# A change to a kernel

A Trainium2 kernel in raw Bass. Each change is traced through the code before it is run; then its result is given, and at the end why.

## The inputs

From the reference program:

~~~python
kernel_name = 'mk_xattn_ffn_d1_seqx_r2_d8ec2c'
~~~

The reference program's inputs, by name, type and shape:

~~~text
x: float32 [8, 100, 512]
ctx_1024: float32 [8, 722, 512]
L0_xattn_in_proj_w: float32 [1536, 512]
L0_xattn_in_proj_b: float32 [1536]
L0_xattn_out_proj_w: float32 [512, 512]
L0_xattn_out_proj_b: float32 [512]
L0_xattn_wq: float32 [512, 512]
L0_xattn_bq: float32 [512]
L0_xattn_wk: float32 [512, 512]
L0_xattn_bk: float32 [512]
L0_xattn_wv: float32 [512, 512]
L0_xattn_bv: float32 [512]
L0_xattn_w1: float32 [2048, 512]
L0_xattn_b1: float32 [2048]
L0_xattn_w2: float32 [512, 2048]
L0_xattn_b2: float32 [512]
L0_xattn_g1: float32 [512]
L0_xattn_be1: float32 [512]
L0_xattn_g2: float32 [512]
L0_xattn_be2: float32 [512]
L0_xattn_g3: float32 [512]
L0_xattn_be3: float32 [512]
L0_ffn_Wg: float32 [512, 8]
L0_ffn_w1: float32 [512, 2048]
L0_ffn_w2: float32 [2048, 512]
~~~

## The kernel

This version passes the check below. Parts that the changes do not touch are left out, as marked.

~~~python
from contextlib import ExitStack
import concourse.bass as bass
from concourse import mybir
F32 = mybir.dt.float32
F32R = mybir.dt.float32r
ALU = mybir.AluOpType
ACT = mybir.ActivationFunctionType
AX = mybir.AxisListType
P = 128
B, T, D = 8, 100, 512
M = 722
FF = 2048
# ... lines 13 to 15 left out
HB = B // 2
KC = D // P
# ... lines 18 to 23 left out
TA = T // 16 * 16
# ... lines 25 to 28 left out
U_Q, U_K, U_VO, S_CQ, S_CK, U_A, U_CV = range(7)
U_F = 7
U_M = U_F + 2 * NF
NU = U_M + 2 * NF
LOADED = [n for n in range(NU) if n not in (U_VO, U_A)]
# ... lines 34 to 52 left out
SLOT = [{U_Q: 0, U_K: 1, U_VO: 3, S_CQ: 0, S_CK: 1, U_A: 0, U_CV: 1, U_F: 0, U_F + 1: 1}.get(
        n, [2, 0, 1][(n - U_F - 2) % 3]) for n in range(NU)]
BEFORE = {n: max((m for m in LAST if m < n and SLOT[m] == SLOT[n]), default=None) for n in range(NU)}
SPLIT_AT = {LAST[BEFORE[n]] + 1: n for n in LOADED[2:] if BEFORE[n] is not None and n not in (U_CV, U_F)}
SPLIT_AT.update({0: U_K, POS[U_A, 0]: U_CV})
assert len(SPLIT_AT) == len(LOADED) - 3
STRASSEN = (U_F + 2, U_F + 4, U_M + 2, U_M + 4, U_M + 6)
# ... lines 60 to 66 left out
BLOCKS_AT = {(U_F, 1): (U_F + 2, [[], [], [], [0, 1, 2, 3, 4]]), (U_F + 1, 1): (U_F + 2, [[5, 6], [], [], []]),
# ... lines 68 to 71 left out
SUMS_AT = {(U_F + 1, 1): (0, [[], [0], [1], [2, 3]]),
           (U_M + 1, 1): (1, [[0], [1], [2], [3]])}
HANDED = [(0, 0), (0, 1), (0, 2), (0, 3), (1, 2), (1, 3), (1, 0), (1, 1)]
WHOLE = [n for n in LOADED if n not in STRASSEN]
# ... lines 76 to 78 left out
POOL_UNITS = (U_Q, S_CQ, S_CK, U_CV, U_F, U_F + 1, U_F + 2, U_M, U_M + 1)
# ... lines 80 to 103 left out
def act_count(n, h, e):
    if n in STRASSEN:
        h, e = part_of(n, HANDED.index((h, e)))
    return sum(handed(m, p) for m, p in ORDER[:POS[n, h]] if act_writes(m)) + e + 1
def dve_count(n, h, e):
    if n in STRASSEN:
        h, e = part_of(n, HANDED.index((h, e)))
# ... lines 111 to 113 left out
def build(nc, x, ctxt, ctxn, wvo, wts, consts, g3, be3, out):
    with ExitStack() as ctx:
        def sem(name):
            return ctx.enter_context(nc.semaphore(name))
# ... lines 118 to 142 left out
        tok = sb("tok", "R3", 0, [T, B, D])
# ... lines 144 to 164 left out
        WH = [sb("WH%d" % i, r, o, [P, KC, D], F32R) for i, (r, o) in enumerate(wat)]
        WL = [sb("WL%d" % i, r, o + 8192, [P, KC, D], F32R) for i, (r, o) in enumerate(wat)]
        WR = sb("WR", "W", 32768, [P, KC, D])
# ... lines 168 to 193 left out
        gv = small("gv", [P, 2 * KC])
        qk = small("qk", [P, KC])
        qks = small("qks", [P, 1])
        ones1 = small("ones1", [P, 1])
        wgS = small("wgS", [P, KC, 2 * NE], F32R)
        vob = small("vob", [P, KC])
        bnst = small("bnst", [T, B, 6])
        mv = small("mv", [T, B, 2])
        veps = small("veps", [T, HB])
        rstd = small("rstd", [T, B])
        nmr = small("nmr", [T, B])
        nhalf = small("nhalf", [T, HB])
        smx = small("smx", [T, B])
        snb = small("snb", [T, B])
        ssum = small("ssum", [T, B])
        srec = small("srec", [T, B])
        cshift = small("cshift", [T, B])
        cscaled = small("cscaled", [T, B])
        gl, gtop, gexp = [sb(name, "R5", o, [T, B, NE]) for name, o in (("gl", 7296), ("gtop", 7552), ("gexp", 7808))]
# ... lines 213 to 219 stand in the diff
        w0_loaded = sem("w0_loaded")
        wk_loaded = sem("wk_loaded")
        consts_loaded = sem("consts_loaded")
        weights_loaded = sem("weights_loaded")
        ct_loaded = [[sem("ct_loaded%d%d" % (r, i)) for i in range(2)] for r in range(2)]
        cn_loaded = [sem("cn_loaded0"), sem("cn_loaded1"), sem("cn_loaded2")]
        cn1_loaded = sem("cn1_loaded")
        xres_loaded = sem("xres_loaded")
        gb_loaded = sem("gb_loaded")
        stored = sem("stored")
        tails_stored = sem("tails_stored")
        pool_init = sem("pool_init")
        pads_set = sem("pads_set")
        pool_step = sem("pool_step")
        rstd_ready = sem("rstd_ready")
        xres_ready = sem("xres_ready")
        w_high = sem("w_high")
# ... lines 237 to 242 stand in the diff
        o_low_pool = sem("o_low_pool")
        vo_made = sem("vo_made")
        vo_high, vo_low = sem("vo_high"), sem("vo_low")
        vo_bias, vob_ready = sem("vo_bias"), sem("vob_ready")
        ct_high, ct_low = sem("ct_high"), sem("ct_low")
        cn_high, cn_low = sem("cn_high"), sem("cn_low")
        cn_low_pool = sem("cn_low_pool")
        small_high, small_low = sem("small_high"), sem("small_low")
        gemm_done = sem("gemm_done")
        act_evac, dve_evac = sem("act_evac"), sem("dve_evac")
        dve_step = sem("dve_step")
        stats_ready = sem("stats_ready")
        nmr_ready = sem("nmr_ready")
        tok_ready = sem("tok_ready")
        to_tok = sem("to_tok")
        to_feat = sem("to_feat")
        x_affine = sem("x_affine")
        x_high, x_ready = sem("x_high"), sem("x_ready")
        s_scores, s_max, s_exp, s_norm = sem("s_scores"), sem("s_max"), sem("s_exp"), sem("s_norm")
# ... lines 262 to 296 left out
        def wait_ct_loaded(eng, b, i):
            r, n = ct_place(b)
            eng.wait_ge(ct_loaded[r][i], 16 * (n + 1))
        def in_cn1(b, i):
            return i == 0 and b >= 2 and b % 2 == 0
        def raw_cn(b, i):
            return cnR1[:, :, :] if in_cn1(b, i) else cnR[:, 2 * i:2 * i + 2, :]
        def wait_cn_loaded(eng, b, i):
            if in_cn1(b, i):
                eng.wait_ge(cn1_loaded, 16 * (b // 2))
            elif i == 0:
                eng.wait_ge(cn_loaded[0], 16 * ((b if b < 2 else (b + 1) // 2) + 1))
            else:
                eng.wait_ge(cn_loaded[i], (16 if i < 2 else 48) * (b + 1))
        def wait_w_low(eng, n, k):
            if n == U_VO:
                eng.wait_ge(vo_low, k + 1)
                return
            if n == U_A:
                eng.wait_ge(qk_low, k + 1)
                return
            here = n in POOL_UNITS
            before = KC * sum((m in POOL_UNITS) == here for m in WHOLE[:WHOLE.index(n)])
# ... lines 320 to 325 stand in the diff
            if n not in (U_Q, U_K):
                before -= KC // 2
            eng.wait_ge(w_low_pool if here else w_low, before + k + 1)
        def wait_cn_low(eng, b, i):
            if b >= 1 and i == 2:
                eng.wait_ge(cn_low_pool, b)
            else:
                eng.wait_ge(cn_low, i + 1 if b == 0 else 3 + 2 * (b - 1) + i + 1)
        def bank(n, h, e):
            return e % 2 if (n, h) == (U_CV, 0) else e
        def raw(ap):
            return ap.bitcast(F32)
        def blocks(n, i):
            if i >= 4:
                x = n == U_M + 6
                return [w[x][:, i - 4, :, :] for w in (WXH, WXL, WXS)]
            ks, es = [(0, 0), (2, 0), (2, D // 2), (0, D // 2)][i]
            return [w[SLOT[n]][:, ks:ks + 2, es:es + D // 2] for w in (WH, WL, WS)]
        def raw_block(ks, es):
            return WR[:, 2 * ks:2 * ks + 2, es * D // 2:(es + 1) * D // 2]
# ... lines 346 to 354 left out
        def wait_block_low(eng, n, i):
            if n == PARTED and i < 3:
                eng.wait_ge(block_low_pool, i + 1)
                return
            at = STRASSEN.index(n)
            on_pool = 3 if at >= STRASSEN.index(PARTED) else 0
            eng.wait_ge(block_low, 7 * at + i + 1 - on_pool)
# ... lines 362 to 364 left out
        operand[U_VO] = (QH, QL)
        operand[U_CV] = (AH, AL)
        for j in range(NF):
            operand[U_F + 2 * j + 1] = operand[U_M + 2 * j + 1] = (AH, AL)
        def wait_operand(eng, n, h, k):
            if n in (U_Q, U_K):
                eng.wait_ge(x_ready, KC * h + k + 1)
            elif n == U_VO:
                eng.wait_ge(s_att_low, KC * h + k + 1)
            elif n == U_A:
                eng.wait_ge(x_ready, 8 + KC * h + k + 1)
            elif n == U_CV:
                eng.wait_ge(c_attT_low, HB * (h + 1))
            elif n >= U_F and (n - U_F) % 2:
                eng.wait_ge(dve_evac, dve_count(n - 1, h, k))
            elif n < U_M:
                eng.wait_ge(x_ready, 16 + KC * h + k + 1)
            else:
                eng.wait_ge(x_ready, 24 + KC * h + k + 1)
# ... lines 384 to 392 stand in the diff
            def load_vo(k):
                sp.dma_start(VR[:, k, :], wvo[0, :, k, :]).then_inc(v_loaded[k], 16)
                sp.dma_start(OR[:, k, :], wvo[1, :, k, :]).then_inc(o_loaded[k], 16)
            load_vo(0)
# ... lines 397 to 410 stand in the diff
                i = LOADED.index(n)
                if n == S_CQ:
                    wait_w_low(sp, U_Q, KC - 1)
                    wait_w_low(sp, U_Q, KC // 2 - 1)
                elif LOADED[i - 1] in STRASSEN:
                    at = STRASSEN.index(LOADED[i - 1])
                    sp.wait_ge(block_sum, 4 * (at + 1))
                    wait_block_low(sp, LOADED[i - 1], 2)
                else:
                    wait_w_low(sp, LOADED[i - 1], KC - 1)
                if n == S_CK:
                    sp.wait_ge(u_q_ready, 1)
                elif n == U_CV:
                    sp.wait_ge(u_k_ready, 1)
                sp.dma_start(WR[:, :, :], wts[i]).then_inc(weights_loaded, 16)
            def load_ct(b):
                for i in range(2):
                    if b == 3:
                        sp.wait_ge(gemm_done, gemm_through(U_A))
                    elif b >= 1:
                        sp.wait_ge(ct_low, 2 * ct_prior(b) + i + 1)
# ... lines 432 to 442 stand in the diff
                        wait_cn_low(sp, b - 2, i)
                    elif b >= 1:
                        wait_cn_low(sp, b - 1, i)
                    if b == 0 and i == 2:
                        sp.wait_ge(pads_set, 1)
                    full = 2 if i < 2 else 1
                    sp.dma_start(raw_cn(b, i)[:, 0:full, :],
                                 ctxn[b, 2 * P * i:2 * P * i + full * P, :].rearrange("(c p) d -> p c d", p=P)
                                 ).then_inc(cn1_loaded if in_cn1(b, i) else cn_loaded[i], 16)
                    if i == 2:
                        rows = (MC - 1) * P
                        sp.dma_start(cnR[0:MLA, MC - 1, :], ctxn[b, rows:rows + MLA, :]).then_inc(cn_loaded[i], 16)
                        sp.dma_start(cnR[MLA:ML, MC - 1, :], ctxn[b, rows + MLA:M, :]).then_inc(cn_loaded[i], 16)
            load_ct(0)
            load_weights(S_CQ)
            load_cn(0)
            load_ct(1)
            load_weights(S_CK)
            load_weights(U_CV)
# ... lines 462 to 471 stand in the diff
                    load_weights(U_F)
            load_weights(U_F + 1)
            load_weights(U_F + 2)
            sp.wait_ge(block_sum, 4)
            sp.wait_ge(to_feat, 24)
            sp.dma_start(tok[0:TA, :, :], x[:, 0:TA].rearrange("b t d -> t b d")).then_inc(xres_loaded, 16)
            sp.dma_start(tok[TA:T, :, :], x[:, TA:T].rearrange("b t d -> t b d")).then_inc(xres_loaded, 16)
            sp.dma_start(g3b[:, :], g3.partition_broadcast(P)).then_inc(gb_loaded, 16)
            sp.dma_start(be3b[:, :], be3.partition_broadcast(P)).then_inc(gb_loaded, 16)
            for n in range(U_F + 3, NU):
                load_weights(n)
            def store(b, a, c):
                sp.dma_start(out[b:b + 2, 0:TA, a:c].rearrange("b t d -> t b d"),
                             outb[0:TA, b:b + 2, a:c]).then_inc(stored, 16)
            last = (KC - 1) * P
            for b in range(0, HB, 2):
                sp.wait_ge(out_ready, b + 2)
                store(b, 0, D)
            for b in range(HB, B, 2):
# ... lines 491 to 498 left out
        def _(pool):
# ... lines 500 to 511 left out
            def split_weights(n, chunks=range(KC)):
                for k in chunks:
                    pool.wait_ge(w_high, KC * WHOLE.index(n) + k + 1)
                    pool.tensor_tensor(WL[SLOT[n]][:, k, :], WR[:, k, :], raw(WH[SLOT[n]][:, k, :]),
                                       ALU.subtract).then_inc(w_low_pool, 1)
            def split_cn(b, i):
                pool.wait_ge(cn_high, 3 * b + i + 1)
                pool.tensor_tensor(cnL[:, 2 * i:2 * i + 2, :], raw_cn(b, i),
                                   raw(cnH[:, 2 * i:2 * i + 2, :]), ALU.subtract).then_inc(cn_low_pool, 1)
            def split_o(k):
                pool.wait_ge(o_high, k + 1)
                pool.tensor_tensor(OL[:, k, :], OR[:, k, :], raw(OH[:, k, :]), ALU.subtract).then_inc(o_low_pool, 1)
            def split_block(n, i):
                pool.wait_ge(block_high, 7 * STRASSEN.index(n) + i + 1)
                hi, lo, _ = blocks(n, i)
                pool.tensor_tensor(lo, raw_block([0, 1, 1][i], [0, 0, 1][i]), raw(hi),
                                   ALU.subtract).then_inc(block_low_pool, 1)
            def sum_blocks(n):
                pool.wait_ge(weights_loaded, 16 * LOADED.index(n))
# ... lines 531 to 539 left out
                done = 4 * STRASSEN.index(n)
                a11, a12, a21, a22 = raw_block(0, 0), raw_block(1, 0), raw_block(0, 1), raw_block(1, 1)
                s2, s3, s1, s4 = [blocks(n, i)[2] for i in range(3, 7)]
                pool.tensor_tensor(s1, a21, a22, ALU.add).then_inc(block_sum, 1)
                pool.wait_ge(block_sum, done + 1)
                pool.tensor_tensor(s2, s1, a11, ALU.subtract).then_inc(block_sum, 1)
                pool.wait_ge(block_sum, done + 2)
                pool.tensor_tensor(s4, a12, s2, ALU.subtract).then_inc(block_sum, 1)
                pool.tensor_tensor(s3, a11, a21, ALU.subtract).then_inc(block_sum, 1)
            def sum_features(f):
                if f == 0:
                    pool.wait_ge(x_ready, 24)
                else:
                    pool.wait_ge(x_copied, 2 * KC)
                b11, b21 = XF[0][:, 0:2, :], XF[0][:, 2:4, :]
                b12, b22 = XF[1][:, 0:2, :], XF[1][:, 2:4, :]
                t2, t3, t4, t1 = [sums(t)[2] for t in range(4)]
                pool.tensor_tensor(t1, b12, b11, ALU.subtract).then_inc(feature_sum, 1)
                pool.wait_ge(feature_sum, 4 * f + 1)
                pool.tensor_tensor(t2, b22, t1, ALU.subtract).then_inc(feature_sum, 1)
                pool.wait_ge(feature_sum, 4 * f + 2)
                pool.tensor_tensor(t4, t2, b21, ALU.subtract).then_inc(feature_sum, 1)
# ... lines 562 to 568 stand in the diff
                pool.wait_ge(w_high, KC * WHOLE.index(U_K) + k + 1)
                pool.tensor_tensor(WL[SLOT[U_K]][:, k, :], WRK[:, k, :], raw(WH[SLOT[U_K]][:, k, :]),
                                   ALU.subtract).then_inc(wk_low_pool, 1)
            inverse_deviation(1, 1)
            pool.wait_ge(vo_made, KC)
            for t in (ctH[0], ctL[0]):
                pool.memset(t[:, :, M:724].bitcast(F32), 0.0).then_inc(pads_set, 1)
            split_weights(S_CQ)
            split_weights(S_CK)
            inverse_deviation(2, 0)
            inverse_deviation(3, 1)
            pool.wait_ge(to_feat, 16)
            for t in (ctH[1], ctL[1]):
                pool.memset(t[:, :, M:724].bitcast(F32), 0.0).then_inc(pads_set, 1)
            for t in prob:
                pool.memset(t[:, M:MC * P], 0.0).then_inc(pads_set, 1)
            split_weights(U_CV)
            for b in range(1, B):
                split_cn(b, 2)
            split_weights(U_F)
            inverse_deviation(4, 0)
            split_weights(U_F + 1)
            inverse_deviation(5, 1)
            pool.wait_ge(dve_evac, dve_count(U_F, 0, KC - 1))
            sum_blocks(U_F + 2)
            sum_features(0)
            sum_blocks(U_F + 4)
            pool.wait_ge(xres_loaded, 32)
            pool.wait_ge(gb_loaded, 32)
            pool.wait_ge(dve_evac, dve_count(U_F + 6, 0, KC - 1))
            for b in range(B):
                pool.tensor_tensor(tok[:, b, :], tok[:, b, :], be3b[0:T, :], ALU.add).then_inc(xres_ready, 1)
# ... lines 601 to 607 stand in the diff
            split_block(PARTED, 1)
            inverse_deviation(9, 1)
            pool.wait_ge(to_feat, 8 * 3 + KC + 1)
            split_block(PARTED, 2)
            sum_blocks(PARTED)
            sum_features(1)
            sum_blocks(U_M + 4)
            sum_blocks(U_M + 6)
        @block.tensor
        def _(pe):
            def unit(n, h, groups=range(KC), chunks=range(KC)):
                at = POS[n, h]
                mh, ml = operand[n]
                for e in groups:
                    pn, ph = ORDER[at - 1]
                    if n == U_VO:
                        pe.wait_ge(s_att_low, KC * h + e + 1)
                    elif (n, h) == (U_CV, 0) and e >= 2:
                        pe.wait_ge(dve_evac, dve_count(n, h, e - 2))
# ... lines 627 to 633 left out
                    elif (pn, ph) == (PARTED, 0):
                        at_parted = STRASSEN.index(PARTED)
# ... lines 636 to 639 left out
                    elif pn == PARTED:
                        pe.wait_ge(before_relu, 8 * STRASSEN.index(PARTED) + e + 3)
                    elif pn in STRASSEN:
                        if e < 2:
                            pe.wait_ge(before_relu, 8 * STRASSEN.index(pn) + e + 3)
                        else:
                            pe.wait_ge(two_summed, 2 * STRASSEN.index(pn) + e - 1)
# ... lines 647 to 652 left out
                    for k in chunks:
# ... lines 654 to 657 left out
                        wh = WH[SLOT[n]][:, k, e * P:(e + 1) * P]
                        wl = WL[SLOT[n]][:, k, e * P:(e + 1) * P]
# ... lines 660 to 668 left out
            def strassen(n, products=range(7)):
                at = STRASSEN.index(n)
# ... lines 671 to 719 left out
            def last_group():
# ... lines 721 to 723 left out
                for c in range(2):
# ... lines 725 to 727 left out
                    for k in range(KC):
                        wh = WH[SLOT[n]][:, k, e * P:(e + 1) * P]
                        wl = WL[SLOT[n]][:, k, e * P:(e + 1) * P]
# ... lines 731 to 734 left out
            def to_features(i, h, tiles):
                pe.wait_ge(tok_ready, 8 * i + HB * (h + 1))
# ... lines 737 to 800 left out
            def combine_cross(k, groups=range(KC)):
                wait_w_low(pe, S_CQ, k)
                wait_w_low(pe, S_CK, k)
                qh, ql = WH[SLOT[S_CQ]], WL[SLOT[S_CQ]]
                kh, kl = WH[SLOT[S_CK]], WL[SLOT[S_CK]]
# ... lines 806 to 830 left out
            def self_attend(h):
                pe.wait_ge(s_probT_sb, h + 1)
                for k in range(KC):
# ... lines 834 to 837 left out
                    for j in range(HB):
                        mm = pe.matmul(ps[:, k, j * T:(j + 1) * T], tok[:, HB * h + j, k * P:(k + 1) * P],
# ... lines 840 to 926 left out
            tiles = [tok[:, 0:HB, :], tok[:, HB:B, :]]
# ... lines 928 to 1022 left out
        def _(act):
            def split_weights(n, k):
                raw_weights = WRK if n == U_K else WR
                if n == U_Q and k == 0:
                    act.wait_ge(w0_loaded, 16)
                elif n == U_Q and k == 2:
                    act.wait_ge(weights_loaded, 16)
                elif n == U_K:
                    act.wait_ge(wk_loaded, 16)
                elif k == 0:
                    act.wait_ge(weights_loaded, 16 * LOADED.index(n))
                if k == 0 and n == U_F:
                    act.wait_ge(ct_low, 2 * B)
                    wait_cn_low(act, B - 2, 0)
                if k == 0 and BEFORE[n] is not None:
                    act.wait_ge(gemm_done, gemm_through(BEFORE[n]))
                elif k == 0 and SLOT[n] == 2:
                    act.wait_ge(ct_low, 2 * B)
                    for i in (1, 2):
                        wait_cn_low(act, B - 1, i)
                act.activation(WH[SLOT[n]][:, k, :], raw_weights[:, k, :], ACT.Copy).then_inc(w_high, 1)
# ... lines 1044 to 1055 left out
            def unit(n, h, groups=range(KC)):
                for e in groups:
                    src = ps[:, bank(n, h, e), 0:HALF]
                    kind = KINDS[n]
                    if act_writes(n):
                        act.wait_ge(gemm_done, gemm_count(n, h, e))
                    if kind == "fp32":
                        dst, col = (qT, C_BQ) if n == U_Q else (kT, C_BK)
                        act.activation(half(dst, h, e), src, ACT.Identity,
                                       bias=cst[:, col + e:col + e + 1]).then_inc(act_evac, 1)
                    elif kind == "split":
                        act.activation(half(AH, h, e), src, ACT.Identity, bias=gv[:, e:e + 1]).then_inc(act_evac, 1)
                    elif kind == "relu_bias":
                        col = C_B1 + KC * ((n - U_F) // 2) + e
                        act.activation(half(AT, h, e), src, ACT.Relu, bias=cst[:, col:col + 1])
                        act.activation(half(AH, h, e), src, ACT.Relu,
                                       bias=cst[:, col:col + 1]).then_inc(act_evac, 1)
                    elif kind == "relu":
                        act.activation(half(AH, h, e), src, ACT.Relu).then_inc(act_evac, 1)
                    elif kind == "down_first":
                        act.activation(half(acc, h, e), src, ACT.Copy).then_inc(act_evac, 1)
                    if POS[n, h] in SPLIT_AT:
                        for k in [[0, 1], [2], [3], []][e]:
                            split_weights(SPLIT_AT[POS[n, h]], k)
                    if (n, h) in SUMS_AT:
                        f, here = SUMS_AT[n, h]
                        for t in here[e]:
                            act.wait_ge(feature_sum, 4 * f + (3 if t == 0 else 4))
                            hi, _, whole = sums(t)
                            act.activation(hi, whole, ACT.Copy).then_inc(feature_high, 1)
                    if (n, h) in BLOCKS_AT:
                        m, here = BLOCKS_AT[n, h]
                        for i in here[e]:
                            split_block(m, i)
            def split_block(n, i):
                at = STRASSEN.index(n)
                hi, _, src = blocks(n, i)
                if i < 3:
                    act.wait_ge(weights_loaded, 16 * LOADED.index(n))
# ... lines 1095 to 1108 left out
            def relu(n, which):
                for i in which:
                    h, e = HANDED[i]
                    act.wait_ge(before_relu, 8 * STRASSEN.index(n) + i + 1)
                    act.activation(half(AH, h, e), half(AT, h, e), ACT.Relu).then_inc(act_evac, 1)
            def strassen(n):
                copy_first(n)
                for p in range(2):
                    if POS[n, p] in SPLIT_AT:
                        for k in range(KC):
                            split_weights(SPLIT_AT[POS[n, p]], k)
# ... lines 1120 to 1126 left out
            def normalise(i, h, dst):
                act.wait_ge(nmr_ready, 2 * i + h + 1)
                for j in range(HB // 2, HB):
                    b = HB * h + j
                    src = tok[:, b, :] if i in (0, 3) else ps[0:T, 4 + j, :]
                    act.activation(dst[:, j, :], src, ACT.Identity, bias=nmr[:, b:b + 1],
                                   scale=rstd[:, b:b + 1]).then_inc(tok_ready, 1)
# ... lines 1134 to 1199 left out
            tiles = [tok[:, 0:HB, :], tok[:, HB:B, :]]
# ... lines 1201 to 1209 left out
            split_weights(U_Q, 0)
            split_weights(U_Q, 1)
            norm_features(0, 0)
            split_weights(U_Q, 2)
            split_weights(U_Q, 3)
            for e in range(KC):
                act.wait_ge(vo_made, e + 1)
                act.activation(WH[SLOT[U_VO]][:, e, :], ps[:, 4 + e, :], ACT.Copy).then_inc(vo_high, 1)
# ... lines 1218 to 1220 left out
            for k in range(KC):
                split_weights(U_K, k)
# ... lines 1223 to 1248 left out
            for e in range(KC):
# ... lines 1250 to 1252 left out
                act.activation(WH[SLOT[U_A]][:, e, :], ps[:, e, :], ACT.Copy).then_inc(qk_high, 1)
# ... lines 1254 to 1259 left out
            for k in range(KC):
                split_weights(U_CV, k)
# ... lines 1262 to 1269 left out
            for b in range(B):
# ... lines 1271 to 1286 left out
                if b == B - 2:
                    for k in range(KC):
                        split_weights(U_F, k)
            normalise(2, 0, xn[0])
            norm_features(2, 0)
            split_weights(U_F + 1, 0)
            split_weights(U_F + 1, 1)
            unit(U_F, 0, [0])
            split_weights(U_F + 1, 2)
            split_weights(U_F + 1, 3)
# ... lines 1297 to 1326 left out
            def store_tail(h, a, c):
                bs = slice(HB * h, HB * (h + 1))
                act.dma_start(out[bs, TA:T, a:c].rearrange("b t d -> t b d"),
                              outb[TA:T, bs, a:c]).then_inc(tails_stored, 16)
# ... lines 1331 to 1338 left out
        def _(dve):
# ... lines 1340 to 1344 left out
            def split_weights(n, k):
                dve.wait_ge(w_high, KC * WHOLE.index(n) + k + 1)
                raw_weights = WRK if n == U_K else WR
                dve.tensor_tensor(WL[SLOT[n]][:, k, :], raw_weights[:, k, :], raw(WH[SLOT[n]][:, k, :]),
                                  ALU.subtract).then_inc(w_low, 1)
            def split_ct(b, i):
                dve.wait_ge(ct_high, 2 * b + i + 1)
                dve.tensor_tensor(ctL[b % 2][:, 2 * i:2 * i + 2, 0:M], raw_ct(b, i),
                                  raw(ctH[b % 2][:, 2 * i:2 * i + 2, 0:M]), ALU.subtract).then_inc(ct_low, 1)
            def split_cn(b, i):
                dve.wait_ge(cn_high, 3 * b + i + 1)
                dve.tensor_tensor(cnL[:, 2 * i:2 * i + 2, :], raw_cn(b, i),
                                  raw(cnH[:, 2 * i:2 * i + 2, :]), ALU.subtract).then_inc(cn_low, 1)
            def unit(n, h, groups=range(KC)):
                for e in groups:
# ... lines 1360 to 1365 left out
                    if kind == "split":
                        dve.scalar_tensor_tensor(out=half(AL, h, e), in0=src, scalar=gv[:, e:e + 1],
                                                 in1=raw(half(AH, h, e)), op0=ALU.add,
                                                 op1=ALU.subtract).then_inc(dve_evac, 1)
                    elif kind == "relu_bias":
                        dve.tensor_tensor(half(AL, h, e), half(AT, h, e), raw(half(AH, h, e)),
                                          ALU.subtract).then_inc(dve_evac, 1)
                    elif kind == "relu":
                        dve.scalar_tensor_tensor(out=half(AL, h, e), in0=src, scalar=0.0, in1=raw(half(AH, h, e)),
                                                 op0=ALU.max, op1=ALU.subtract).then_inc(dve_evac, 1)
# ... lines 1376 to 1379 left out
                    elif kind == "residual":
                        col = C_CBV
                        bias = vob[:, e:e + 1] if n == U_VO else cst[:, col + e:col + e + 1]
                        settle(dve.scalar_tensor_tensor(out=half(XS, h, e), in0=src,
                                                        scalar=bias,
                                                        in1=raw(half(XH, h, e)), op0=ALU.add, op1=ALU.add))
                        dve.tensor_tensor(half(XS, h, e), half(XS, h, e), raw(half(XL, h, e)),
# ... lines 1387 to 1393 left out
                    if POS[n, h] in SPLIT_AT and SPLIT_AT[POS[n, h]] not in POOL_UNITS:
                        for k in [[0, 1], [2], [3], []][e]:
                            split_weights(SPLIT_AT[POS[n, h]], k)
                    if (n, h) in SUMS_AT:
                        f, here = SUMS_AT[n, h]
                        for t in here[e]:
                            dve.wait_ge(feature_high, 4 * f + t + 1)
                            hi, lo, whole = sums(t)
                            dve.tensor_tensor(lo, whole, raw(hi), ALU.subtract).then_inc(feature_low, 1)
                    if (n, h) in BLOCKS_AT:
                        m, here = BLOCKS_AT[n, h]
                        for i in here[e]:
                            split_block(m, i)
            def split_block(n, i):
                if n == PARTED and i < 3:
                    return
                dve.wait_ge(block_high, 7 * STRASSEN.index(n) + i + 1)
                hi, lo, whole = blocks(n, i)
                whole = raw_block([0, 1, 1][i], [0, 0, 1][i]) if i < 3 else whole
                dve.tensor_tensor(lo, whole, raw(hi), ALU.subtract).then_inc(block_low, 1)
            def strassen(n, parts=range(2)):
                at = STRASSEN.index(n)
                def add(i, e, dst, other, done, op=ALU.add, col=None):
                    dve.wait_ge(gemm_done, product(n, i, e))
                    src = ps[:, product_banks(n)[i] + e, 0:HALF]
                    if op == ALU.subtract:
# ... lines 1420 to 1426 left out
                def low(i):
                    h, e = HANDED[i]
                    dve.wait_ge(act_evac, act_count(n, h, e))
                    dve.scalar_tensor_tensor(out=half(AL, h, e), in0=half(AT, h, e), scalar=0.0,
                                             in1=raw(half(AH, h, e)), op0=ALU.max,
                                             op1=ALU.subtract).then_inc(dve_evac, 1)
                if 0 in parts:
# ... lines 1434 to 1436 left out
                    for p in range(2):
                        if POS[n, p] in SPLIT_AT and SPLIT_AT[POS[n, p]] not in POOL_UNITS:
                            for k in range(KC):
                                split_weights(SPLIT_AT[POS[n, p]], k)
# ... lines 1441 to 1453 left out
                for e in range(2):
                    dve.wait_ge(three_summed, 2 * at + e + 1)
                    add(4, e, half(AT, 0, 2 + e), half(AT, 1, 2 + e), before_relu, ALU.subtract, 2 + e)
# ... lines 1457 to 1469 left out
                for n, h in stretch:
                    if n not in STRASSEN:
                        unit(n, h)
                    elif h == 0:
                        strassen(n)
            def bias_product(u, w, col, n, ready, chunks=range(KC)):
                for k in chunks:
                    if n is not None:
                        dve.wait_ge(w_high, KC * WHOLE.index(n) + k + 1)
                    b = cst[:, col + k:col + k + 1]
                    if k == 0:
                        ins = dve.tensor_scalar(u[:, :], w[:, 0, :], b, None, ALU.mult)
                    else:
                        ins = dve.scalar_tensor_tensor(out=u[:, :], in0=w[:, k, :], scalar=b, in1=u[:, :],
                                                       op0=ALU.mult, op1=ALU.add)
                    if k < KC - 1:
                        settle(ins)
                    else:
                        ins.then_inc(ready, 1)
            def statistics(h, before, js=range(HB)):
# ... lines 1490 to 1497 stand in the diff
                    else:
                        dve.wait_ge(to_tok, before + j + 1)
                        st = dve.bn_stats(bnst[:, b, :], ps[0:T, 4 + j, :])
                if js[-1] < HB - 1:
                    return
                settle(st)
                for j in range(HB):
                    ag = dve.bn_aggr(mv[:, HB * h + j, :], bnst[:, HB * h + j, :])
                settle(ag)
                dve.tensor_scalar(veps[:, :], mv[:, HB * h:HB * (h + 1), 1], EPS, None,
                                  ALU.add).then_inc(stats_ready, 1)
            def normalise(i, h, dst):
                dve.wait_ge(rstd_ready, {0: h, 1: 2 + h, 2: 4 + h, 3: 7 + 2 * h}[i] + 1)
                cols = slice(HB * h, HB * (h + 1))
                dve.scalar_tensor_tensor(out=nmr[:, cols], in0=mv[:, cols, 0], scalar=-1.0, in1=rstd[:, cols],
                                         op0=ALU.mult, op1=ALU.mult).then_inc(nmr_ready, 1)
                for j in range(HB // 2):
                    b = HB * h + j
                    src = tok[:, b, :] if i in (0, 3) else ps[0:T, 4 + j, :]
                    dve.tensor_scalar(dst[:, j, :], src, mv[:, b, 0:1], rstd[:, b:b + 1], ALU.subtract,
                                      ALU.mult).then_inc(tok_ready, 1)
# ... lines 1519 to 1524 left out
            def norm_features(i, h, chunks=range(KC)):
                for k in chunks:
# ... lines 1527 to 1529 left out
                    dve.tensor_tensor(half(XL, h, k), src, raw(half(XH, h, k)), ALU.subtract).then_inc(x_ready, 1)
# ... lines 1531 to 1555 left out
            def self_attended(h):
                for k in range(KC):
                    dve.wait_ge(s_att_high, KC * h + k + 1)
                    dve.tensor_tensor(half(QL, h, k), ps[:, k, 0:HALF], raw(half(QH, h, k)),
                                      ALU.subtract).then_inc(s_att_low, 1)
# ... lines 1561 to 1567 left out
            def cross_probT(b):
                dve.wait_ge(c_probT_high, b + 1)
                dve.tensor_tensor(ptL[b % 2][:, :].rearrange("p (i m) -> p i m", i=2), ps[:, 6:8, 0:3 * T],
                                  raw(ptH[b % 2][:, :].rearrange("p (i m) -> p i m", i=2)),
                                  ALU.subtract).then_inc(c_probT_low, 1)
# ... lines 1573 to 1575 left out
            def cross_attendedT(b):
                dve.wait_ge(c_attT_high, b + 1)
                dve.tensor_tensor(tokens(AL, b), ps[:, 3, 0:KC * T].rearrange("p (k t) -> p k t", k=KC),
                                  raw(tokens(AH, b)), ALU.subtract).then_inc(c_attT_low, 1)
            def last_scale(h, js):
                dve.wait_ge(stats_ready, 7 + 2 * h)
                dve.wait_ge(gb_loaded, 32)
                for j in js:
                    b = HB * h + j
                    z = dve.scalar_tensor_tensor(out=tok2[:, b, :], in0=ps[0:T, 4 + j, :], scalar=mv[:, b, 0:1],
                                                 in1=g3b[0:T, :], op0=ALU.subtract, op1=ALU.mult)
                settle(z)
            def last_residual(h, js):
                dve.wait_ge(rstd_ready, 6 + 2 * h + 1)
                dve.wait_ge(xres_ready, HB * (h + 1))
                for j in js:
                    b = HB * h + j
                    z = dve.scalar_tensor_tensor(out=tok[:, b, :], in0=tok2[:, b, :], scalar=rstd[:, b:b + 1],
                                                 in1=tok[:, b, :], op0=ALU.mult, op1=ALU.add)
                settle(z)
            def last_norm(h, first, second):
                unit(*first, [0])
                statistics(h, 16 + HB * h)
                unit(*first, [1])
                last_scale(h, [0, 1])
                unit(*first, [2])
                last_scale(h, [2, 3])
                unit(*first, [3])
                last_residual(h, range(HB))
                unit(*second, [0])
# ... lines 1606 to 1612 stand in the diff
                cols = ps[0:T, 6, 0:2 * B * NE].rearrange("p (b e) -> p b e", b=B)
                settle(dve.tensor_copy(gl[:, :, :], cols[:, :, 0:NE]))
                settle(dve.tensor_tensor(gl[:, :, :], cols[:, :, NE:2 * NE], gl[:, :, :], ALU.add))
                for b in range(B):
                    tp = dve.max(gtop[:, b, :], gl[:, b, :])
                settle(tp)
                dve.tensor_tensor(gexp[:, :, :], gl[:, :, :], gtop[:, :, 0:1].to_broadcast([T, B, NE]),
                                  ALU.subtract).then_inc(g_shift, 1)
                dve.tensor_tensor(gsm[:, 0, :], gtop[:, :, 1], gtop[:, :, 0], ALU.subtract).then_inc(g_shift, 1)
            def gate_weights():
                dve.wait_ge(g_exp, 1)
                settle(dve.tensor_reduce(gsm[:, 1, :], gexp[:, :, :], AX.X, ALU.add))
                settle(dve.reciprocal(gsm[:, 2, :], gsm[:, 1, :]))
                settle(dve.tensor_tensor(gsm[:, 3, :], gsm[:, 0, :], gsm[:, 2, :], ALU.mult))
                settle(dve.tensor_tensor(gsm[:, 4, :], gsm[:, 2, :], gsm[:, 3, :], ALU.add))
                settle(dve.tensor_scalar(gsm[:, 4, :], gsm[:, 4, :], F32_EPS, None, ALU.max))
                settle(dve.reciprocal(gsm[:, 5, :], gsm[:, 4, :]))
                settle(dve.tensor_tensor(gsm[:, 2, :], gsm[:, 2, :], gsm[:, 5, :], ALU.mult))
                settle(dve.tensor_tensor(gsm[:, 3, :], gsm[:, 3, :], gsm[:, 5, :], ALU.mult))
                dve.tensor_tensor(gsm[:, 6, :], gsm[:, 2, :], gsm[:, 3, :], ALU.add).then_inc(g_weight, 1)
            def finish(h, chunks, before):
                dve.wait_ge(g_weight, 1)
                cols = slice(chunks[0] * P, (chunks[-1] + 1) * P)
                for j in range(HB):
                    b = HB * h + j
                    dve.wait_ge(to_tok, before + j + 1)
                    dve.scalar_tensor_tensor(out=outb[:, b, cols], in0=ps[0:T, 4 + j, cols],
                                             scalar=gsm[:, 6, b:b + 1], in1=tok[:, b, cols], op0=ALU.mult,
                                             op1=ALU.add).then_inc(out_ready, 1)
            tiles = [tok[:, 0:HB, :], tok[:, HB:B, :]]
            tiles2 = [tok2[:, 0:HB, :], tok2[:, HB:B, :]]
            def split_v(k):
                dve.wait_ge(v_high, k + 1)
                dve.tensor_tensor(VL[:, k, :], VR[:, k, :], raw(VH[:, k, :]), ALU.subtract).then_inc(v_low, 1)
            def split_o(k):
                dve.wait_ge(o_high, k + 1)
                dve.tensor_tensor(OL[:, k, :], OR[:, k, :], raw(OH[:, k, :]), ALU.subtract).then_inc(o_low, 1)
# ... lines 1650 to 1658 left out
            for k in range(KC // 2, KC):
                dve.wait_ge(w_high, k + 1)
                dve.tensor_tensor(WL[SLOT[U_Q]][:, k, :], WR[:, k, :], raw(WH[SLOT[U_Q]][:, k, :]),
                                  ALU.subtract).then_inc(w0_low, 1)
            for e in range(KC):
                dve.wait_ge(vo_high, e + 1)
                dve.tensor_tensor(WL[SLOT[U_VO]][:, e, :], ps[:, 4 + e, :], raw(WH[SLOT[U_VO]][:, e, :]),
                                  ALU.subtract).then_inc(vo_low, 1)
            statistics(1, None)
            split_weights(U_K, 0)
            split_weights(U_K, 1)
# ... lines 1670 to 1672 left out
            dve.tensor_tensor(wgS[:, :, NE:2 * NE], cst[:, C_WG:C_ALL].rearrange("p (k e) -> p k e", k=KC),
                              raw(wgS[:, :, 0:NE]), ALU.subtract).then_inc(small_low, 1)
# ... lines 1675 to 1683 left out
            bias_product(u_q, WR, C_CBK, S_CQ, u_q_ready)
# ... lines 1685 to 1691 left out
            bias_product(u_k, WR, C_CBQ, S_CK, u_k_ready, [0])
            unit(U_VO, 0, [2])
            bias_product(u_k, WR, C_CBQ, S_CK, u_k_ready, [1])
            unit(U_VO, 0, [3])
            bias_product(u_k, WR, C_CBQ, S_CK, u_k_ready, [2, 3])
# ... lines 1697 to 1713 left out
            for e in range(KC):
# ... lines 1715 to 1717 left out
                dve.tensor_tensor(WL[SLOT[U_A]][:, e, :], ps[:, e, :], raw(WH[SLOT[U_A]][:, e, :]),
                                  ALU.subtract).then_inc(qk_low, 1)
# ... lines 1720 to 1849 left out
~~~

## The check

Each version is built for the chip and then run in the instruction-level simulator with its race detector on. The run must end, and the outputs must be finite and agree with the reference within bounds. A version can fail by a data race, a semaphore race, a deadlock, NaN or inf, wrong values, a read of memory that it has not written, or a refusal by the build. The simulator fills memory that was never written with NaN and refuses most reads of bytes that still belong to an earlier tile.

## Change 1, to the kernel above

~~~diff
--- before.py
+++ after.py
@@ -213,7 +213,7 @@
         gsm = small("gsm", [T, 8, B])
         assert off[0] <= 2976, off[0]
         ps = ctx.enter_context(nc.psum_tensor("ps", [P, 8, 512], F32))
-        x_loaded = [sem("x_loaded%d" % i) for i in range(4)]
+        x_loaded = [sem("x_loaded%d" % b) for b in range(B)]
         x_tail = [sem("x_tail0"), sem("x_tail1")]
         v_loaded = [sem("v_loaded%d" % k) for k in range(KC)]
         o_loaded = [sem("o_loaded%d" % k) for k in range(KC)]
@@ -237,6 +237,7 @@
         w_low = sem("w_low")
         w_low_pool = sem("w_low_pool")
         w0_low = sem("w0_low")
+        um_low = sem("um_low")
         wk_low_pool = sem("wk_low_pool")
         v_high, v_low = sem("v_high"), sem("v_low")
         o_high, o_low = sem("o_high"), sem("o_low")
@@ -320,6 +321,11 @@
             if n == U_Q and k >= KC // 2:
                 eng.wait_ge(w0_low, k - KC // 2 + 1)
                 return
+            if n == U_M and k == KC - 1:
+                eng.wait_ge(um_low, 1)
+                return
+            if here and n > U_M:
+                before -= 1
             if n == U_K and k >= KC // 2:
                 eng.wait_ge(wk_low_pool, k - KC // 2 + 1)
                 return
@@ -384,9 +390,9 @@
         block = ctx.enter_context(nc.Block())
         @block.sync
         def _(sp):
-            def load_x(i):
-                sp.dma_start(tok[0:TA, 2 * i:2 * i + 2, :], x[2 * i:2 * i + 2, 0:TA].rearrange("b t d -> t b d")
-                             ).then_inc(x_loaded[i], 16)
+            def load_x(h):
+                for b in range(HB * h, HB * (h + 1)):
+                    sp.dma_start(tok[0:TA, b, :], x[b, 0:TA]).then_inc(x_loaded[b], 16)
             def load_x_tail(h):
                 bs = slice(HB * h, HB * (h + 1))
                 sp.dma_start(tok[TA:T, bs, :], x[bs, TA:T].rearrange("b t d -> t b d")).then_inc(x_tail[h], 16)
@@ -397,14 +403,12 @@
             load_vo(1)
             load_x_tail(0)
             load_x(0)
-            load_x(1)
             load_vo(2)
             load_vo(3)
             sp.dma_start(WR[:, 0:2, :], wts[0, :, 0:2, :]).then_inc(w0_loaded, 16)
             sp.dma_start(WR[:, 2:KC, :], wts[0, :, 2:KC, :]).then_inc(weights_loaded, 16)
             load_x_tail(1)
-            load_x(2)
-            load_x(3)
+            load_x(1)
             sp.dma_start(cst[:, :], consts).then_inc(consts_loaded, 16)
             sp.dma_start(WRK[:, :, :], wts[1]).then_inc(wk_loaded, 16)
             def load_weights(n):
@@ -432,11 +436,11 @@
                     sp.dma_start(raw_ct(b, i),
                                  ctxt[b, 2 * P * i:2 * P * (i + 1), :].rearrange("(k p) m -> p k m", p=P)
                                  ).then_inc(ct_loaded[ct_place(b)[0]][i], 16)
-            def load_cn(b):
+            def load_cn(b, pieces=range(3)):
                 if b == 0:
                     wait_w_low(sp, U_K, KC // 2 - 1)
                     wait_w_low(sp, U_K, KC - 1)
-                for i in range(3):
+                for i in pieces:
                     if i == 0 and b == 2:
                         sp.wait_ge(gemm_done, gemm_through(U_A))
                     elif i == 0 and b >= 3:
@@ -462,10 +466,13 @@
             load_cn(1)
             load_ct(2)
             load_ct(3)
+            load_cn(2, [0])
             load_ct(4)
             for b in range(B):
                 if b + 2 < B:
-                    load_cn(b + 2)
+                    load_cn(b + 2, [1, 2])
+                if b + 3 < B:
+                    load_cn(b + 3, [0])
                 if b + 5 < B:
                     load_ct(b + 5)
                 if b == 3:
@@ -562,7 +569,7 @@
                 pool.tensor_tensor(t3, b22, b12, ALU.subtract).then_inc(feature_sum, 1)
             split_o(1)
             inverse_deviation(0, 0)
-            pool.wait_ge(nmr_ready, 1)
+            pool.wait_ge(tok_ready, HB)
             split_o(3)
             split_weights(U_Q, range(KC // 2))
             for k in range(KC // 2, KC):
@@ -601,7 +608,6 @@
             inverse_deviation(6, 0)
             split_weights(U_M, range(KC - 1))
             inverse_deviation(7, 0)
-            split_weights(U_M, [KC - 1])
             split_weights(U_M + 1)
             inverse_deviation(8, 1)
             split_block(PARTED, 0)
@@ -1490,8 +1496,7 @@
                 for j in js:
                     b = HB * h + j
                     if before is None:
-                        if j % 2 == 0:
-                            dve.wait_ge(x_loaded[b // 2], 16)
+                        dve.wait_ge(x_loaded[b], 16)
                         if j == 0:
                             dve.wait_ge(x_tail[h], 16)
                         st = dve.bn_stats(bnst[:, b, :], tok[:, b, :])
@@ -1606,7 +1611,12 @@
                 statistics(h, None, [0, 1])
                 unit(*second, [1])
                 statistics(h, None, [2, 3])
-                unit(*second, [2, 3])
+                unit(*second, [2])
+                if h == 0:
+                    dve.wait_ge(w_high, KC * WHOLE.index(U_M) + KC)
+                    dve.tensor_tensor(WL[SLOT[U_M]][:, KC - 1, :], WR[:, KC - 1, :],
+                                      raw(WH[SLOT[U_M]][:, KC - 1, :]), ALU.subtract).then_inc(um_low, 1)
+                unit(*second, [3])
                 normalise(3, h, tiles2[h])
             def gate_top():
                 dve.wait_ge(g_cols, 1)
~~~

### Trace

1. The diff, in order.
- `x_loaded`: four semaphores become eight, one per batch.
- New semaphore `um_low`.
- `wait_w_low`: `U_M` with k = 3 waits `um_low` 1, and later Pool units count one less.
- `load_x(h)`: four DMAs of `tok[0:96, b, :]`, one per batch. The calls change to `load_x(0)` and `load_x(1)`.
- `load_cn` takes pieces. Piece 0 of batch b+3 is issued ahead of the other pieces.
- Pool waits `tok_ready` 4 in place of `nmr_ready` 1.
- Pool splits only chunks 0 to 2 of `U_M`.
- `statistics` waits `x_loaded[b]` for each batch.
- `last_norm(0)` on DVE subtracts chunk 3 of `U_M` and increments `um_low`.

2. x loads. TA = 96. Each DMA writes `tok[0:96, b, :]` from `x[b, 0:96]`, so both sides are 96 by 512. With h = 0, b runs 0..3; with h = 1, b runs 4..7. Each adds 16 to its own semaphore. `statistics` waits `x_loaded[b]` 16 before each `bn_stats`, and `x_tail[h]` at j = 0. The ACT reads of tok in `normalise` follow `nmr_ready`, which DVE raises after those statistics. Every batch is covered by a full count of 16, which is what the Trainium skill's DMA page requires for landed data.

3. Pool's new wait. Can `tok_ready` reach 4 from the wrong increments? `normalise(0, 0)` gives 2 from DVE and 2 from ACT. DVE's h = 1 increments need `rstd_ready` 2, which comes from `inverse_deviation(1, 1)`. Pool issues that after this wait, so only the h = 0 increments can meet 4. Can it hang? Both halves need only `rstd_ready` 1, from `inverse_deviation(0, 0)`, issued before the wait. ACT runs `nmr_ready`-gated work there as before. No cycle appears.

4. `load_cn`. Piece 0 of even b ≥ 2 goes to `cnR1`; odd b goes to `cnR[:, 0:2]`.
- Batch 2: waits for `gemm_through(U_A)`, which `load_ct(3)` has just waited for too.
- Trip b = 0: cn(2, [1, 2]) waits for the low parts of batch 1, then cn(3, [0]) waits `wait_cn_low(1, 0)`, the previous user of `cnR[:, 0:2]`.
- Trip b = 3: cn(5, [1, 2]) waits on batch 4; cn(6, [0]) waits on (4, 0), the previous user of `cnR1`. Then comes `load_weights(U_F)`, which ACT needs only at b = 6.
- Trip b = 4: cn(7, [0]) waits on (5, 0).
- Trip b = 5: cn(7, [1, 2]) is last.

Counts on `cn_loaded[0]` follow batches 0, 1, 3, 5, 7, matching `(b + 1) // 2 + 1`. Each load waits for a consumer of the previous one, so two never fill one count together. This hunk closes.

5. Counting in `wait_w_low`. NF = 4 follows from the unit layout, giving `U_F` = 7 and `U_M` = 15. `WHOLE` drops 9, 11, 17, 19, 21. The Pool units after `U_M` in `WHOLE` are just 16. For 16, `before` falls by one, and Pool now makes three increments for `U_M`, so the count agrees. For `U_M` with k = 0..2 the count is unchanged. With k = 3, only `um_low` is waited.

6. New DVE operands. `WL`, `WR` and `WH` chunk 3 are all [128, 512] in SBUF, the same form as DVE's `split_weights`. Before it stands `w_high >= KC * WHOLE.index(U_M) + KC`, which is all four ACT copies of `U_M`. Since ACT waited `weights_loaded` before those copies, WR chunk 3 is landed. SLOT[15] = (15 - 9) % 3 = 0, entry 2; its previous user is unit 12, whose matmuls ACT waited for through `gemm_through(BEFORE[n])`. The write to `WL` is ordered.

7. PE consumers. A PE reader of `U_M` that walks k = 0..3 meets the Pool count for 0..2 and `um_low` for 3. That covers every chunk.

8. SP as consumer. `load_weights(U_M + 1)` overwrites all of `WR[:, :, :]`. Its predecessor in `LOADED` is `U_M`, not a Strassen unit, so it takes the `else`: `wait_w_low(sp, LOADED[i - 1], KC - 1)`. That is now `eng.wait_ge(um_low, 1); return`. Formerly this was the count of Pool's fourth subtraction of `U_M`, which stood for chunks 0 to 2 as well. Now `um_low` is a DVE increment. Does it imply that Pool has finished reading `WR[:, 0:3, :]`?

9. Pool's order is `inverse_deviation(6, 0)`, `split_weights(U_M, range(KC - 1))`, `inverse_deviation(7, 0)`. DVE's order in `last_norm(0)` is `last_residual`, then second[0], statistics, second[1], statistics, second[2], the new subtraction, second[3], `normalise(3, 0)`.
- `last_residual` waits `rstd_ready` 6 + 0 + 1 = 7, the end of `inverse_deviation(6, 0)`: before the Pool splits of `U_M`.
- `normalise(3, 0)` waits `rstd_ready` 7 + 0 + 1 = 8, the end of `inverse_deviation(7, 0)`: after the splits, but also after `um_low` is raised.
- The `w_high` wait brings only ACT's copies, which precede Pool's subtractions.

So none of the printed waits between these two points carries Pool's chunks 0..2.

10. Could PE carry it? The wait for gemm results in second[2] would have to follow a PE wait on `U_M`'s low parts. A `U_M` matmul needs `x_ready` 24 + k + 1, which comes after `normalise(3, 0)`, later than the new subtraction. So second cannot be `U_M` in `last_norm(0)`, and PE has no cause to wait on its low parts yet. The arguments of `last_norm` are in left-out lines, but this dependence fixes the point.

11. SP's other waits in this call: the special lines for `S_CK` and `U_CV` do not apply. The contrast is `S_CQ`, where two waits are written because `U_Q`'s chunks are shared between Pool and DVE; `U_M` received no such second wait. The DMA write to WR chunks 0..2 and Pool's reads of them are therefore unordered.

12. Hang check. If ACT blocks on unit 16's weights during second, SP needs `um_low`, and DVE needs gemm results of second's group 2. The printed lines show no need of ACT's blocked copy there; left-out wait lines leave a small doubt.

13. Weighing. The x loads, the context loads, the Pool wait and the counts close. The replaced wait leaves SP free to overwrite WR beside Pool's subtractions of `U_M` chunks 0..2. Even if Pool is usually early, nothing orders them, so the race detector is expected to report it. The forecast is a data race.

Verdict before the run: it fails with a data race (chance of passing: 7 in 100).

### Result

The version failed with a data race.

~~~text
RaceCondition: Single-core race (core 0)
WRITE(WR_112) without proper synchronization with prior op READ(WR_112) which is Pool instruction #77, but this WRITE is only synchronized with Pool instructions through #76. The current op is SDMA packets on HWDGE queue of SP (qSPDynamicHW) engines 0,1,2,3,4,5,6,7,8,9,10,11,12,13,14,15 (#94 on engine 0).
Prior Instruction I-487 :  PL TensorTensor wait:S[w_high]>=45 out=[dt.float32r@WL2_110_set:[[2048, 128], [1, 512]]] in=[dt.float32@WR_112_set:[[2048, 128], [1, 512]], dt.float32@WH2_106_set:[[2048, 128], [1, 512]]] op=AluOpType.subtract  update:S[w_low_pool]++1
Current Instruction I-319 :  SP DMACopy wait:S[um_low]>=1 out=[dt.float32@WR_112_set:[[2048, 128], [1, 2048]]] in=[dt.float32@wts_in_set+3670016:[[2048, 128], [1, 2048]]] queue=qSPDynamicHW mode=Copy oob_is_err=True cce_op=AluOpType.bypass single_packet=False ant_dge_precooked=True  update:S[weights_loaded]+=16
~~~

## Trying a fix

Steps 8 to 11 found this. I-319 (`um_low` >= 1, offset 3670016 = 14 * 262144, the load of unit 16) overwrites `WR` beside I-487, Pool #77 (`w_high` >= 45), chunk 0 of `U_M`. SP needs `w_low_pool` through chunk 2, as `S_CQ` has its second wait.

~~~diff
--- before.py
+++ after.py
@@ -423,4 +423,6 @@
                 else:
                     wait_w_low(sp, LOADED[i - 1], KC - 1)
+                    if n == U_M + 1:
+                        wait_w_low(sp, U_M, KC - 2)
                 if n == S_CK:
                     sp.wait_ge(u_q_ready, 1)
~~~

The new wait is `w_low_pool` >= 22 + 2 + 1 = 25, Pool's third `U_M` subtraction, so all reads of `WR` precede the load. Increment 26 needs the copies of unit 16, hence this load, so the count is not shared. Pool's three subtractions need only `rstd` work that `last_residual` already required and `w_high` up to 47, so no cycle is added. A second race in left-out lines remains possible. Chance of passing: 88 in 100.

The patched version passed the check.

The run confirms that the added wait on Pool's third `U_M` subtraction cures the race, and that no second fault was hidden in this check; the patched version was not run on a chip. Every part of change 1 stays, and the only overlap given up is the unsafe one of that load with Pool's reads. No other printed place shows the same slip.

## Why change 1 failed

The race detector's message gives the rule for this pair: a DMA's write must be synchronised with another engine's prior read of the same bytes. Before change 1 one wait, for Pool's fourth `U_M` subtraction, stood for all four, since Pool makes them in order. The Trainium skill's architecture overview calls unsynchronised concurrent access to one memory a real hazard, so a chip could compute wrong low parts when the DMA lands early (not run).

The trace in hindsight. The forecast was right. Step 8 decided it by asking whether `um_low` implies Pool's reads of chunks 0 to 2, and steps 9 and 10 hold: neither `rstd_ready` 7 nor PE carries them. Step 5's "NF = 4 follows from the unit layout" rests on a left-out definition, though `FF` and `D` and the DMA offset agree with 4. Step 7 rests on left-out PE lines for its chunk order, and step 6 on the left-out `LAST` for unit 12. The passing run of the patched version settles the hang doubt of step 12 and, for the simulator, the closures of steps 2 to 7.

To carry over. When one chunk of a buffer's readers moves to another engine with its own semaphore, check each wait on the last chunk that stood for all chunks, above all the one before the DMA that refills the whole buffer.
